# A change to a kernel

A Trainium2 kernel in Tile. Each change is traced through the code before it is run; then its result is given, and at the end why.

## The inputs

From the reference program:

~~~python
kernel_name = 'mk_conv_seq_d2_conv_nhwc128_c3e75e'
~~~

The reference program's inputs, by name, type and shape:

~~~text
x: float32 [8, 128, 128, 128]
L0_conv_w_qkv: float32 [128, 384]
L0_conv_w_out: float32 [128, 128]
L0_conv_b_out: float32 [128]
L0_conv_gamma: float32 [128]
L0_conv_beta: float32 [128]
L1_conv_Win: float32 [128, 512]
L1_conv_conv_w: float32 [256, 1, 3, 3]
L1_conv_conv_b: float32 [256]
L1_conv_Wxproj: float32 [256, 10]
L1_conv_dt_weight: float32 [4, 256, 8]
L1_conv_A_log: float32 [1024, 1]
L1_conv_D_param: float32 [1024]
L1_conv_dt_bias: float32 [1024]
L1_conv_gamma: float32 [256]
L1_conv_beta: float32 [256]
L1_conv_Wout: float32 [256, 128]
~~~

## The kernel

This version passes the check below. Lines that stand in the diff are not repeated here, as marked.

~~~python
from contextlib import ExitStack
import concourse.bass as bass
import concourse.tile as tile
from concourse import mybir
# ... lines 5 to 10 stand in the diff
PSUM = bass.MemoryType.PSUM
DRAM = bass.MemoryType.DRAM
P = 128
B = 8
H = W = 128
L = H * W
NH, HD = 4, 32
NC2 = 2
R = 8
K = 4
GW = 4
GN = GW * H
NG = W // GW
CH = 1024
CW = CH // H
NCH = L // CH
# ... lines 27 to 38 stand in the diff
            if 0 <= t - lag < n:
                stage(t - lag)
# ... lines 41 to 47 stand in the diff
    wp = ctx.enter_context(tc.tile_pool(name="l0w", bufs=3))
    sm = ctx.enter_context(tc.tile_pool(name="l0s", bufs=4))
    ps = ctx.enter_context(tc.tile_pool(name="l0p", bufs=7, space=PSUM))
    psc = ctx.enter_context(tc.tile_pool(name="l0pc", bufs=1, space=PSUM))
    ident = const.tile([P, P], F32, name="ident")
    make_identity(nc, ident)
    ones = const.tile([P, P], F32, name="ones")
    nc.vector.memset(ones, 1.0)
    half = const.tile([P, GW], F32, name="half")
# ... lines 57 to 62 stand in the diff
    for i in range(GW):
        nc.sync.dma_start(bb[:, i, :], b_out.to_broadcast([P, P]))
    gb = const.tile([P, 2], F32, name="gb")
    nc.sync.dma_start(gb[:, 0:1], gamma)
    nc.sync.dma_start(gb[:, 1:2], beta)
    mean = const.tile([P, 2], F32, name="mean")
    nc.vector.tensor_reduce(mean[:, 0:1], wo, AX.X, ALU.add)
    nc.vector.tensor_reduce(mean[:, 1:2], bb[:, 0, :], AX.X, ALU.add)
    nc.vector.tensor_scalar(mean, mean, 1.0 / P, None, ALU.mult)
    nc.vector.tensor_scalar(wo, wo, mean[:, 0:1], None, ALU.subtract)
    nc.vector.tensor_scalar(bb, bb, mean[:, 1:2], None, ALU.subtract)
    vts, ctxs = [], []
    for i in range(3):
        vt = const.tile([P, GW, P + 1], F32, name=f"vt{i}")
        nc.vector.memset(vt[:, :, P : P + 1], 1.0)
        vts.append(vt)
    for i in range(2):
        cn = const.tile([P, P], F32, name=f"ctxn{i}")
        nc.vector.memset(cn, 0.0)
        ctxs.append(cn)
    def load(b):
        x = xp.tile([P, W, H], F32, name="x")
        for i in range(8):
# ... lines 86 to 98 stand in the diff
        nc.vector.tensor_scalar(dg, ident, m, None, ALU.mult)
        pm = ps.tile([P, P], F32, name="pm", tag="ps")
        nc.tensor.matmul(pm, ones, dg, start=True, stop=True)
        mb = sm.tile([P, 1, P], F32, name="mb", bufs=2)
        nc.scalar.copy(mb[:, 0, :], pm)
        return mb
    def context(b, x, mb):
        pc = psc.tile([P, P + 1], F32, name="pc")
        eks = {}
        def project(g):
            xg = x[:, g * GW : (g + 1) * GW, :]
            pk = ps.tile([P, GW, P], F32, name="pkT", tag="ps")
            nc.tensor.matmul(pk, wq[:, P : 2 * P], xg, start=True, stop=True)
            pv = ps.tile([P, GW, P], F32, name="pvT", tag="ps")
            nc.tensor.matmul(pv, wq[:, 2 * P : 3 * P], xg, start=True, stop=True)
            eks[g] = ek = wp.tile([P, GW, P], F32, name="ek")
            nc.vector.tensor_tensor(ek, pk, mb.to_broadcast([P, GW, P]), ALU.subtract)
            nc.scalar.copy(vts[g % 3][:, :, 0:P], pv)
            nc.scalar.activation(ek, ek, AF.Exp)
        def add(g):
            ek = eks.pop(g)
            for i in range(GW):
                nc.tensor.matmul(
                    pc, ek[:, i, :], vts[g % 3][:, i, :],
                    start=(g == 0 and i == 0), stop=(g == NG - 1 and i == GW - 1),
                )
        pipeline(NG, deepest_first(project, add))
        rs = sm.tile([P, 1], F32, name="rs")
        nc.vector.reciprocal(rs, pc[:, P : P + 1])
        cn = ctxs[b % 2]
        for h in range(NH):
            s = slice(HD * h, HD * h + HD)
# ... lines 131 to 137 stand in the diff
            qm = sm.tile([P, GW * NH, 1], F32, name="qm")
            nc.vector.tensor_reduce(qm, pq, AX.X, ALU.max)
            qs[g] = q = wp.tile([P, GW * NH, HD], F32, name="q", bufs=4)
            nc.vector.tensor_tensor(q, pq, qm.to_broadcast([P, GW * NH, HD]), ALU.subtract)
            nc.scalar.activation(q, q, AF.Exp)
        def normalize(g):
            q = qs[g]
            t = sm.tile([P, GW * NH, 1], F32, name="qs")
            nc.vector.tensor_reduce(t, q, AX.X, ALU.add)
            nc.vector.reciprocal(t, t)
            nc.gpsimd.tensor_tensor(q, q, t.to_broadcast([P, GW * NH, HD]), ALU.mult)
        def through_wo(g):
            q = qs.pop(g).rearrange("p (w n) d -> p w (n d)", w=GW)
            pg = ps.tile([P, GW, P], F32, name="pg", tag="ps")
            for i in range(GW):
                nc.tensor.matmul(pg[:, i, :], q[:, i, :], wo, start=True, stop=True)
            gs[g] = gt = wp.tile([P, GW, P], F32, name="gt")
            nc.scalar.copy(gt, pg)
        def through_context(g):
            po = ps.tile([P, GW, P], F32, name="po", tag="ps")
            nc.tensor.matmul(po, cn, gs.pop(g), start=True, stop=True)
            os[g] = o = wp.tile([P, GW, P], F32, name="o", bufs=5)
            nc.vector.tensor_tensor(o, po, bb, ALU.add)
            vs[g] = sq = wp.tile([P, GW, P], F32, name="sq")
            nc.scalar.activation(sq, o, AF.Square)
        def variance(g):
            var = sm.tile([P, GW], F32, name="var")
            nc.vector.tensor_reduce(var, vs[g], AX.X, ALU.add)
            nc.gpsimd.tensor_scalar(var, var, 1.0 / P, EPS0, ALU.mult, ALU.add)
            vs[g] = rstd = sm.tile([P, GW, 1], F32, name="rstd")
            nc.gpsimd.tensor_tensor(rstd[:, :, 0], var, half, ALU.pow)
        def scale(g):
            o = os[g]
            nc.vector.tensor_tensor(o, o, vs.pop(g).to_broadcast([P, GW, P]), ALU.mult)
        def finish(g):
            o = os.pop(g)
# ... lines 174 to 200 stand in the diff
    io = ctx.enter_context(tc.tile_pool(name="l1i", bufs=2))
    wp = ctx.enter_context(tc.tile_pool(name="l1w", bufs=6))
    ps = ctx.enter_context(tc.tile_pool(name="l1p", bufs=4, space=PSUM))
    ident = const.tile([P, P], F32, name="ident1")
# ... lines 205 to 210 stand in the diff
    nc.sync.dma_start(cw, conv_w.rearrange("(c p) t -> p c t", p=P))
    cb = const.tile([P, NC2], F32, name="cb")
# ... lines 213 to 218 stand in the diff
        nc.gpsimd.memset(xb, 0.0)
        xbs.append(xb)
        xd = const.tile([P, CH], F32, name=f"xd{i}")
        nc.gpsimd.memset(xd, 0.0)
# ... lines 223 to 246 stand in the diff
            x1s[g] = t = io.tile([P, CH], F32, name="x1t", bufs=1)
            nc.sync.dma_start(t, x1[b][:, g * CH : g * CH + CH])
        def project(g):
            x = x1s.pop(g)
            xb = xbs[g % 2]
            for c in range(NC2):
                px = ps.tile([P, CW, H], F32, name="pxb", tag="ps")
                for hf in range(2):
                    nc.tensor.matmul(
                        px[:, hf * 4 : hf * 4 + 4, :], wi[:, c * P : c * P + P],
                        x[:, hf * 512 : hf * 512 + 512], start=True, stop=True,
                    )
                nc.scalar.copy(xb[:, c, 1 : CW + 1, 1 : H + 1], px)
            inner = slice(1, H + 1)
            if g == 0:
                nc.gpsimd.memset(xb[:, :, 0, :], 0.0)
            else:
                old = xbs[(g - 1) % 2]
                nc.scalar.copy(old[:, :, CW + 1, inner], xb[:, :, 1, inner])
# ... lines 266 to 281 stand in the diff
            accs[g] = []
            for c in range(NC2):
                acc = wp.tile([P, CW, H], F32, name="acc", tag="w")
                nc.scalar.activation(acc, at(g, c, 0, 0), AF.Copy, scale=cw[:, c, 4:5])
                for dh in (-1, 0, 1):
                    t = 3 * (dh + 1)
                    tap = io.tile([P, CW, H], F32, name="tap", bufs=3)
                    nc.scalar.activation(tap, at(g, c, -1, dh), AF.Copy, scale=cw[:, c, t : t + 1])
                    nc.gpsimd.tensor_tensor(acc, acc, tap, ALU.add)
                accs[g].append(acc)
        def conv_next(g):
            for c, acc in enumerate(accs[g]):
                for dw, dh in ((0, -1), (0, 1), (1, -1), (1, 0), (1, 1)):
                    t = 3 * (dh + 1) + dw + 1
                    nc.vector.scalar_tensor_tensor(
                        acc, at(g, c, dw, dh), cw[:, c, t : t + 1], acc, ALU.mult, ALU.add
                    )
        def finish(g):
# ... lines 300 to 310 stand in the diff
                nc.sync.dma_start(ubs[b, NAT, c][:, g * CH : g * CH + CH], ub)
        pipeline(
            NCH,
            [
                (0, load), (2, conv_back), (3, finish), (5, by_b),
# ... lines 316 to 378 stand in the diff
        nc.tensor.matmul(pb, bt, wg[:, c, :], start=(c == 0), stop=(c == NC2 - 1))
    bw = const.tile([P, P], F32, name="bw")
# ... lines 381 to 562 stand in the diff
    "L0_conv_gamma", "L0_conv_beta", "L1_conv_conv_b", "L1_conv_A_log", "L1_conv_D_param",
    "L1_conv_gamma", "L1_conv_beta",
)
def _laid_out(name, v):
    if name == "x":
        return v.transpose(0, 3, 2, 1)
    if name == "L1_conv_dt_weight":
        return v.transpose(0, 2, 1)
    if name == "L1_conv_conv_w":
        return v.reshape(v.shape[0], 9)
    if name in _ROWS:
        return v.reshape(1, -1)
    if name in _COLUMNS:
        return v.reshape(-1, 1)
    return v
def kernel(**inputs):
    import numpy as np
    import concourse.bacc as bacc
    from concourse.bass_utils import run_bass_kernel_spmd
    nc = bacc.Bacc("TRN2", target_bir_lowering=False, num_devices=1)
    arrays, args = {}, {}
    for name, v in inputs.items():
        v = np.ascontiguousarray(_laid_out(name, np.asarray(v)))
        arrays[f"in_{name}"] = v
        args[name] = nc.dram_tensor(f"in_{name}", v.shape, mybir.dt.from_np(v.dtype), kind="ExternalInput").ap()
    out = nc.dram_tensor("out_0", (B, H, W, P), F32, kind="ExternalOutput").ap()
    with tile.TileContext(nc) as tc:
        tile_kernel(tc, args, out)
    r = run_bass_kernel_spmd(nc, [arrays], core_ids=[0])
    return r.results[0]["out_0"]
~~~

## The check

Each version is built for the chip and then run in the instruction-level simulator with its race detector on. The run must end, and the outputs must be finite and agree with the reference within bounds. A version can fail by a data race, a semaphore race, a deadlock, NaN or inf, wrong values, a read of memory that it has not written, or a refusal by the build. The simulator fills memory that was never written with NaN and refuses most reads of bytes that still belong to an earlier tile. Tile gives a tile its slot at its first write; tiles of one tag take their slots in the order in which the code first writes them, while other ready work may be reordered; a deadlock over slots is found when the kernel is built.

## Change 1, to the kernel above

~~~diff
--- before.py
+++ after.py
@@ -5,6 +5,7 @@
 from concourse.masks import make_identity
 from concourse._compat import with_exitstack
 F32 = mybir.dt.float32
+BF16 = mybir.dt.bfloat16
 AF = mybir.ActivationFunctionType
 ALU = mybir.AluOpType
 AX = mybir.AxisListType
@@ -27,12 +28,11 @@
 EPS0 = 1e-3
 EPS1 = 1e-5
 NAT, TURN = 0, 1
-def load_exp_ln_tables(nc):
-    nc.scalar.add_instruction(
-        mybir.InstLoadActFuncSet(
-            name=nc.get_next_instruction_name(), act_func_set_id=6, engine=mybir.EngineType.Activation
-        )
-    )
+def split3(nc, parts, x):
+    for j in range(3):
+        nc.vector.tensor_copy(parts[j], x)
+        if j < 2:
+            nc.vector.tensor_tensor(x, x, parts[j], ALU.subtract)
 def pipeline(n, stages):
     for t in range(n + max(lag for lag, _ in stages)):
         for lag, stage in stages:
@@ -41,7 +41,7 @@
 def deepest_first(*stages):
     return [(i, s) for i, s in reversed(list(enumerate(stages)))]
 @with_exitstack
-def layer0(ctx: ExitStack, tc, xT, w_qkv, w_out, b_out, gamma, beta, x1):
+def layer0(ctx: ExitStack, tc, xT, w_qkv, w_out, b_out, gamma, beta, win, x1, zs):
     nc = tc.nc
     const = ctx.enter_context(tc.tile_pool(name="l0c", bufs=1))
     xp = ctx.enter_context(tc.tile_pool(name="l0x", bufs=2))
@@ -57,6 +57,8 @@
     nc.vector.memset(half, -0.5)
     wq = const.tile([P, 3 * P], F32, name="wq")
     nc.sync.dma_start(wq, w_qkv)
+    wz = const.tile([P, NC2 * P], F32, name="wz")
+    nc.sync.dma_start(wz, win[:, NC2 * P :])
     wo = const.tile([P, P], F32, name="wo")
     nc.sync.dma_start(wo, w_out)
     bb = const.tile([P, GW, P], F32, name="bb")
@@ -86,13 +88,26 @@
             s = slice(16 * i, 16 * i + 16)
             nc.sync.dma_start(x[:, s, :], xT[b, :, s, :])
         return x
-    def row_max(x):
+    def gate(b, x, g):
+        v = x.rearrange("p w h -> p h w") if b % K >= 2 else x
+        z = wp.tile([P, NC2, GW, P], F32, name="z", bufs=2)
+        for c in range(NC2):
+            pz = ps.tile([P, GW, P], F32, name="pz", tag="ps")
+            nc.tensor.matmul(
+                pz, wz[:, c * P : c * P + P], v[:, g * GW : (g + 1) * GW, :], start=True, stop=True
+            )
+            nc.scalar.activation(z[:, c], pz, AF.Silu)
+        dst = zs[b].rearrange("c p l -> p c l")[:, :, g * GN : g * GN + GN]
+        nc.sync.dma_start(dst, z.rearrange("p c w h -> p c (w h)"))
+    def row_max(x, gate_of):
         mx = sm.tile([P, NG], F32, name="mx", bufs=2)
         for g in range(NG):
             pk = ps.tile([P, GW, P], F32, name="pk", tag="ps")
             for i in range(GW):
                 nc.tensor.matmul(pk[:, i, :], x[:, g * GW + i, :], wq[:, P : 2 * P], start=True, stop=True)
             nc.vector.tensor_reduce(mx[:, g : g + 1], pk, AX.XY, ALU.max)
+            if gate_of:
+                gate(*gate_of, g)
         m = sm.tile([P, 1], F32, name="m")
         nc.vector.tensor_reduce(m, mx, AX.X, ALU.max)
         dg = sm.tile([P, P], F32, name="dg", bufs=2)
@@ -131,7 +146,7 @@
             nc.vector.tensor_scalar(cn[s, s], pc[s, s], rs[s, :], HD**-0.5, ALU.mult, ALU.mult)
         return cn
     def attend(b, x, cn):
-        qs, gs, os, vs, xs = {}, {}, {}, {}, {}
+        qs, gs, os, vs = {}, {}, {}, {}
         def query(g):
             pq = ps.tile([P, GW * NH, HD], F32, name="pq", tag="ps")
             nc.tensor.matmul(pq, wq[:, 0:P], x[:, g * GW : (g + 1) * GW, :], start=True, stop=True)
@@ -174,27 +189,28 @@
             pt = ps.tile([P, GW, P], F32, name="pt", tag="ps")
             for i in range(GW):
                 nc.tensor.transpose(pt[:, i, :], o[:, i, :], ident)
-            if g % 2 == 0:
-                xs[g // 2] = wp.tile([P, 2, GW, P], F32, name="x1t")
-            y = xs[g // 2][:, g % 2]
+            y = wp.tile([P, GW, P], F32, name="x1t")
             nc.scalar.activation(y, pt, AF.Identity, bias=gb[:, 1:2], scale=gb[:, 0:1])
-            nc.gpsimd.tensor_tensor(y, y, x[:, g * GW : (g + 1) * GW, :], ALU.add)
+            xg = x[:, g * GW : (g + 1) * GW, :]
+            nc.gpsimd.tensor_tensor(xg, y, xg, ALU.add)
             if g % 2 == 1:
-                t = xs.pop(g // 2).rearrange("p a w h -> p (a w h)")
+                t = x[:, (g - 1) * GW : (g + 1) * GW, :].rearrange("p w h -> p (w h)")
                 nc.sync.dma_start(x1[b][:, (g - 1) * GN : (g + 1) * GN], t)
         pipeline(
             NG,
             deepest_first(query, normalize, through_wo, through_context, variance, scale, finish),
         )
-    x = load(0)
+    x, before = load(0), None
     for b in range(B):
+        mb = row_max(x, before)
         nxt = load(b + 1) if b + 1 < B else None
-        mb = row_max(x)
         cn = context(b, x, mb)
         attend(b, x, cn)
-        x = nxt
+        x, before = nxt, (b, x)
+    for g in range(NG):
+        gate(*before, g)
 @with_exitstack
-def layer1_front(ctx: ExitStack, tc, x1, win, conv_w, conv_b, wxp, us, ubs, xds, zs):
+def layer1_front(ctx: ExitStack, tc, x1, win, conv_w, conv_b, wxp, d_par, ubs, xds, xps, gs):
     nc = tc.nc
     const = ctx.enter_context(tc.tile_pool(name="l1c", bufs=1))
     big = ctx.enter_context(tc.tile_pool(name="l1b", bufs=1))
@@ -205,6 +221,8 @@
     make_identity(nc, ident)
     bsel = const.tile([P, P], F32, name="bsel")
     nc.vector.tensor_copy(bsel, ident[:, R : R + 1].to_broadcast([P, P]))
+    one3 = const.tile([3, P], BF16, name="one3")
+    nc.vector.memset(one3, 1.0)
     wi = const.tile([P, 4 * P], F32, name="wi")
     nc.sync.dma_start(wi, win)
     cw = const.tile([P, NC2, 9], F32, name="cw")
@@ -213,6 +231,8 @@
     nc.sync.dma_start(cb, conv_b.rearrange("(c p) o -> p (c o)", p=P))
     wx = const.tile([P, NC2, R + 2], F32, name="wx")
     nc.sync.dma_start(wx, wxp.rearrange("(c p) r -> p c r", p=P))
+    sd = const.tile([P, K, NC2], F32, name="sd")
+    nc.sync.dma_start(sd, d_par.rearrange("(k c p) o -> p k (c o)", p=P, c=NC2))
     xbs, xdt = [], []
     for i in range(2):
         xb = const.tile([P, NC2, CW + 2, H + 2], F32, name=f"xb{i}")
@@ -223,24 +243,6 @@
         xdt.append(xd)
     ures = big.tile([P, NC2, L], F32, name="ures")
     uturn = ures.rearrange("p c (w h) -> p c h w", h=H)
-    def rows(b, order, i, u):
-        px = ps.tile([P, CH], F32, name="px", tag="ps")
-        for hf in range(2):
-            for c in range(NC2):
-                nc.tensor.matmul(
-                    px[0 : R + 2, hf * 512 : hf * 512 + 512], wx[:, c, :], u(c, hf),
-                    start=(c == 0), stop=(c == NC2 - 1),
-                )
-        xd = xdt[i % 2]
-        nc.scalar.copy(xd[0 : R + 2, :], px[0 : R + 2, :])
-        nc.sync.dma_start(xds[b, order, :, i * CH : i * CH + CH], xd[0 : R + 2, :])
-        return xd
-    def spread(xd):
-        pb = ps.tile([P, CH], F32, name="pb", tag="ps")
-        for hf in range(2):
-            s = slice(hf * 512, hf * 512 + 512)
-            nc.tensor.matmul(pb[:, s], bsel, xd[:, s], start=True, stop=True)
-        return pb
     def natural(b):
         x1s, xd, accs = {}, {}, {}
         def load(g):
@@ -266,16 +268,6 @@
                 nc.scalar.copy(xb[:, :, 0, inner], old[:, :, CW, inner])
             if g == NCH - 1:
                 nc.gpsimd.memset(xb[:, :, CW + 1, :], 0.0)
-            for c in range(NC2):
-                pz = ps.tile([P, CH], F32, name="pz", tag="ps")
-                for hf in range(2):
-                    s = slice(hf * 512, hf * 512 + 512)
-                    nc.tensor.matmul(
-                        pz[:, s], wi[:, (2 + c) * P : (3 + c) * P], x[:, s], start=True, stop=True
-                    )
-                    z = io.tile([P, 512], F32, name="z")
-                    nc.scalar.activation(z, pz[:, s], AF.Silu)
-                    nc.sync.dma_start(zs[b, c][:, g * CH + hf * 512 : g * CH + hf * 512 + 512], z)
         def at(g, c, dw, dh):
             return xbs[g % 2][:, c, 1 + dw : 1 + dw + CW, 1 + dh : 1 + dh + H]
         def conv_back(g):
@@ -300,11 +292,22 @@
             for c, acc in enumerate(accs.pop(g)):
                 u = ures[:, c, g * CH : g * CH + CH]
                 nc.scalar.activation(u, acc.rearrange("p w h -> p (w h)"), AF.Silu, bias=cb[:, c : c + 1])
-                nc.sync.dma_start(us[b, NAT, c][:, g * CH : g * CH + CH], u)
         def by_rows(g):
-            xd[g] = rows(b, NAT, g, lambda c, hf: ures[:, c, g * CH + hf * 512 : g * CH + hf * 512 + 512])
+            px = ps.tile([P, CH], F32, name="px", tag="ps")
+            for hf in range(2):
+                s = slice(hf * 512, hf * 512 + 512)
+                for c in range(NC2):
+                    u = ures[:, c, g * CH + hf * 512 : g * CH + hf * 512 + 512]
+                    nc.tensor.matmul(px[0 : R + 2, s], wx[:, c, :], u, start=(c == 0), stop=(c == NC2 - 1))
+            xd[g] = t = xdt[g % 2]
+            nc.scalar.copy(t[0 : R + 2, :], px[0 : R + 2, :])
+            nc.sync.dma_start(xds[b][:, g * CH : g * CH + CH], t[0 : R + 2, :])
         def by_b(g):
-            pb = spread(xd.pop(g))
+            t = xd.pop(g)
+            pb = ps.tile([P, CH], F32, name="pb", tag="ps")
+            for hf in range(2):
+                s = slice(hf * 512, hf * 512 + 512)
+                nc.tensor.matmul(pb[:, s], bsel, t[:, s], start=True, stop=True)
             for c in range(NC2):
                 ub = wp.tile([P, CH], F32, name="ub", tag="w")
                 nc.vector.tensor_tensor(ub, ures[:, c, g * CH : g * CH + CH], pb, ALU.mult)
@@ -316,63 +319,116 @@
                 (1, project), (4, by_rows), (2, conv_next),
             ],
         )
+    def split(b):
+        half = (R + 2) // 2
+        for i in range(2):
+            r = slice(i * half, i * half + half)
+            x = wp.tile([P, half, H], F32, name="xw", tag="w")
+            nc.sync.dma_start(x, xds[b].rearrange("r (w h) -> w r h", h=H)[:, r, :])
+            pt = ps.tile([P, half, P], F32, name="ptx", tag="ps")
+            for j in range(half):
+                nc.tensor.transpose(pt[:, j, :], x[:, j, :], ident)
+            y = wp.tile([P, half, W], F32, name="xh", tag="w")
+            nc.scalar.copy(y, pt)
+            for order, v in ((TURN, y), (NAT, x)):
+                q = io.tile([P, 3, half, P], BF16, name="parts", tag="tap", bufs=3)
+                split3(nc, [q[:, j] for j in range(3)], v)
+                dst = xps[b, order].rearrange("j r (a e) -> a j r e", e=P)
+                for j in range(3):
+                    nc.sync.dma_start(dst[:, j, r, :], q[:, j])
     def turned(b):
-        xd = {}
-        def part(i, c, hf=None):
-            if hf is None:
-                return uturn[:, c, i * CW : i * CW + CW, :]
-            return uturn[:, c, i * CW + hf * 4 : i * CW + hf * 4 + 4, :]
-        def by_rows(i):
-            xd[i] = rows(b, TURN, i, lambda c, hf: part(i, c, hf))
+        g, s = b % 2, b // 2
+        def uf(c, i):
+            m = NCH - 1 - i if s % 2 == 1 else i
+            if s >= 2:
+                v = uturn[:, c, m * CW : m * CW + CW, :]
+            else:
+                v = ures[:, c, m * CH : m * CH + CH].rearrange("p (a b) -> p a b", b=H)
+            return v[:, ::-1, ::-1] if s % 2 == 1 else v
+        def sums(i):
             for c in range(NC2):
-                ut = wp.tile([P, CW, W], F32, name="ut", tag="w")
-                (nc.scalar.copy if c else nc.vector.tensor_copy)(ut, part(i, c))
-                nc.sync.dma_start(us[b, TURN, c][:, i * CH : i * CH + CH], ut.rearrange("p h w -> p (h w)"))
+                t = wp.tile([P, CW, H], F32, name="g", tag="w")
+                d = sd[:, s, c : c + 1]
+                dst = gs[g, c][:, i * CH : i * CH + CH].rearrange("p (a b) -> p a b", b=H)
+                if s == 0:
+                    nc.scalar.activation(t, uf(c, i), AF.Copy, scale=d)
+                else:
+                    nc.sync.dma_start(t, dst)
+                    nc.vector.scalar_tensor_tensor(t, uf(c, i), d, t, ALU.mult, ALU.add)
+                nc.sync.dma_start(dst, t)
         def by_b(i):
-            pb = spread(xd.pop(i))
+            br = io.tile([3, CH], BF16, name="br", tag="z")
+            nc.sync.dma_start(br, xps[b, TURN, :, R, i * CH : i * CH + CH])
+            pb = ps.tile([P, CW, W], F32, name="pbt", tag="ps")
+            for hf in range(2):
+                nc.tensor.matmul(
+                    pb[:, hf * 4 : hf * 4 + 4, :], one3, br[:, hf * 512 : hf * 512 + 512],
+                    start=True, stop=True,
+                )
             for c in range(NC2):
                 ub = wp.tile([P, CW, W], F32, name="ubt", tag="w")
-                nc.vector.tensor_tensor(ub, part(i, c), pb.rearrange("p (h w) -> p h w", w=W), ALU.mult)
+                nc.vector.tensor_tensor(ub, uturn[:, c, i * CW : i * CW + CW, :], pb, ALU.mult)
                 nc.sync.dma_start(ubs[b, TURN, c][:, i * CH : i * CH + CH], ub.rearrange("p h w -> p (h w)"))
-        pipeline(NCH, deepest_first(by_rows, by_b))
+        split(b)
+        for i in range(NCH):
+            sums(i)
+        for i in range(NCH):
+            by_b(i)
     for b in range(B):
         natural(b)
         turned(b)
 @with_exitstack
-def layer1_scan(ctx: ExitStack, tc, us, ubs, xds, zs, dtw, dtb, a_log, d_par, gamma, beta, w_out, out):
+def layer1_scan(ctx: ExitStack, tc, ubs, xps, zs, gs, dtw, dtb, a_log, gamma, beta, w_out, out):
     nc = tc.nc
     const = ctx.enter_context(tc.tile_pool(name="l2c", bufs=1))
     big = ctx.enter_context(tc.tile_pool(name="l2b", bufs=1))
     wp = ctx.enter_context(tc.tile_pool(name="l2w", bufs=3))
-    op = ctx.enter_context(tc.tile_pool(name="l2o", bufs=1))
     sm = ctx.enter_context(tc.tile_pool(name="l2s", bufs=4))
-    pd = ctx.enter_context(tc.tile_pool(name="l2pd", bufs=2, space=PSUM))
-    pe = ctx.enter_context(tc.tile_pool(name="l2pe", bufs=2, space=PSUM))
+    px = ctx.enter_context(tc.tile_pool(name="l2px", bufs=3, space=PSUM))
+    pe = ctx.enter_context(tc.tile_pool(name="l2pe", bufs=1, space=PSUM))
+    dram = ctx.enter_context(tc.tile_pool(name="l2d", bufs=1, space=DRAM))
     tc.strict_bb_all_engine_barrier()
-    load_exp_ln_tables(nc)
     sa = const.tile([P, K, NC2], F32, name="sa")
     nc.sync.dma_start(sa, a_log.rearrange("(k c p) o -> p k (c o)", p=P, c=NC2))
     nc.scalar.activation(sa, sa, AF.Exp)
     nc.vector.tensor_scalar(sa, sa, -1.0, None, ALU.mult)
-    sd = const.tile([P, K, NC2], F32, name="sd")
-    nc.sync.dma_start(sd, d_par.rearrange("(k c p) o -> p k (c o)", p=P, c=NC2))
+    D2 = 2 * P
+    wparts = dram.tile([3, R, K, D2], BF16, name="wparts")
+    bparts = dram.tile([3, K, D2], BF16, name="bparts")
+    for dst, src, rows in ((wparts, dtw.rearrange("k r d -> r k d"), R), (bparts, dtb.rearrange("o (k d) -> o k d", d=D2), 1)):
+        x = wp.tile([rows, K, D2], F32, name="w32", tag="sp", bufs=5)
+        nc.sync.dma_start(x, src)
+        q = wp.tile([rows, 3, K, D2], BF16, name="w16", tag="ub", bufs=4)
+        split3(nc, [q[:, j] for j in range(3)], x)
+        for j in range(3):
+            if rows == 1:
+                nc.sync.dma_start(dst[j : j + 1], q[:, j])
+            else:
+                nc.sync.dma_start(dst[j], q[:, j])
+    NR = 9 * R
     half = const.tile([P, GW], F32, name="half2")
     nc.vector.memset(half, -0.5)
     rws, dws = [], []
+    for i in range(3):
+        t = const.tile([P, CH], BF16, name=f"rows{i}")
+        nc.gpsimd.memset(t, 0.0)
+        nc.gpsimd.memset(t[64:96, :], 1.0)
+        rws.append(t)
     for i in range(2):
-        t = const.tile([P, CH], F32, name=f"rows{i}")
-        nc.gpsimd.memset(t, 0.0)
-        nc.gpsimd.memset(t[0 : R + 1, :], 1.0)
-        rws.append(t)
-        t = const.tile([P, 2 * P], F32, name=f"dtw{i}")
+        t = const.tile([P, D2], BF16, name=f"dtw{i}")
         nc.gpsimd.memset(t, 0.0)
         dws.append(t)
+    csel = const.tile([P, P], BF16, name="csel")
+    nc.gpsimd.memset(csel, 0.0)
+    nc.gpsimd.memset(csel[96:99, :], 1.0)
     wg = const.tile([P, NC2, P], F32, name="wg")
     nc.sync.dma_start(wg, w_out.rearrange("(c p) m -> p c m", p=P))
     gb = const.tile([P, 2, NC2], F32, name="gb2")
     nc.sync.dma_start(gb[:, 0, :], gamma.rearrange("(c p) o -> p (c o)", p=P))
     nc.sync.dma_start(gb[:, 1, :], beta.rearrange("(c p) o -> p (c o)", p=P))
-    pb = pe.tile([P, P], F32, name="pbw", tag="pm")
+    mean = const.tile([P, P], F32, name="mean2")
+    nc.vector.memset(mean, 1.0 / (NC2 * P))
+    pb = pe.tile([P, P], F32, name="pbw", tag="pt")
     for c in range(NC2):
         bt = sm.tile([P, P], F32, name="bt", bufs=1)
         nc.vector.tensor_copy(bt, gb[:, 1, c : c + 1].to_broadcast([P, P]))
@@ -381,182 +437,229 @@
     nc.vector.tensor_copy(bw, pb)
     for c in range(NC2):
         nc.vector.tensor_scalar(wg[:, c, :], wg[:, c, :], gb[:, 0, c : c + 1], None, ALU.mult)
-    mean = const.tile([P, P], F32, name="mean2")
-    nc.vector.memset(mean, 1.0 / (NC2 * P))
+    pb = pe.tile([P, P], F32, name="pbm", tag="pt")
+    for c in range(NC2):
+        nc.tensor.matmul(pb, mean, wg[:, c, :], start=(c == 0), stop=(c == NC2 - 1))
+    for c in range(NC2):
+        nc.vector.tensor_tensor(wg[:, c, :], wg[:, c, :], pb, ALU.subtract)
     y = big.tile([P, NC2, L], F32, name="y")
     yturn = y.rearrange("p c (w h) -> p c h w", h=H)
-    n_dw = 0
     class Slot:
-        def __init__(self, o, s, first):
-            nonlocal n_dw
-            self.o, self.s, self.first = o, s, first
+        def __init__(self, n, o, s):
+            self.o, self.s = o, s
             self.b, self.k = o // 4 + 2 * s, o % 4
             self.back = self.k % 2 == 1
             self.order = NAT if self.k >= 2 else TURN
             self.dt_image, dt_dir = 2 * self.k + self.b // 4, self.b % 4
             self.dt_order = NAT if dt_dir >= 2 else TURN
             self.dt_turned_back = self.back != (dt_dir % 2 == 1)
-            self.y_turned_back = self.back != (s % 2 == 1)
-            self.y_order = NAT if s >= 2 else TURN
-            self.dw = dws[n_dw % 2]
-            n_dw += 1
-            self.state = [None, None]
+            self.y_turned = (self.order == TURN) != (s >= 2)
+            self.y_back = s % 2 == 1
+            self.dw = dws[n % 2]
         def weights(self):
-            nc.sync.dma_start(self.dw[0:R, :], dtw[self.k])
-            nc.sync.dma_start(self.dw[R : R + 1, :], dtb[:, self.s * 2 * P : (self.s + 1) * 2 * P])
+            w = self.dw
+            for i in range(3):
+                for j in range(3):
+                    at = 24 * j + 8 * i
+                    nc.sync.dma_start(w[at : at + R, :], wparts[j, :, self.k, :])
+            nc.sync.dma_start(w[NR : NR + 3, :], bparts[:, self.s, :])
         def at(self, i):
             return NCH - 1 - i if self.back else i
-        def y_at(self, c, i):
-            m = self.at(i)
-            if self.y_turned_back:
-                m = NCH - 1 - m
-            if self.y_order == NAT:
-                v = y[:, c, m * CH : m * CH + CH].rearrange("p (a b) -> p a b", b=H)
+        def y_at(self, i, hf):
+            m = 2 * self.at(i) + hf
+            if self.y_back:
+                m = 2 * NCH - 1 - m
+            if self.y_turned:
+                v = yturn[:, :, m * GW : m * GW + GW, :]
             else:
-                v = yturn[:, c, m * CW : m * CW + CW, :]
-            return v[:, ::-1, ::-1] if self.y_turned_back else v
+                v = y[:, :, m * GN : m * GN + GN].rearrange("p c (a b) -> p c a b", b=H)
+            return v[:, :, ::-1, ::-1] if self.y_back else v
     units = []
     for o in range(B):
-        slots = [2, 0, 1, 3] if o % 2 == 0 else [3, 0, 1, 2]
-        for n, s in enumerate(slots):
-            sl = Slot(o, s, n == 0)
-            units += [(sl, i, c) for i in range(NCH) for c in range(NC2)]
-    ut, ubt, sp, da, xs, cs, pds = {}, {}, {}, {}, {}, {}, {}
+        for s in ([3, 0, 1, 2] if o % 4 < 2 else [1, 2, 3, 0]):
+            sl = Slot(len(units) // NCH, o, s)
+            units += [(sl, i) for i in range(NCH)]
+    ubt, sp, da, st = {}, {}, {}, {}
+    def fill_y(o, m):
+        nc.sync.dma_start(y[:, :, m * CH : m * CH + CH], gs[o // 4].rearrange("c p l -> p c l")[:, :, m * CH : m * CH + CH])
     def load(n):
-        sl, i, c = units[n]
+        sl, i = units[n]
         m = sl.at(i)
-        if c == 0:
-            if i == 0:
-                sl.weights()
-            rw = rws[(n // 2) % 2]
-            md = NCH - 1 - m if sl.dt_turned_back else m
-            nc.sync.dma_start(rw[0:R, :], xds[sl.dt_image, sl.dt_order, 0:R, md * CH : md * CH + CH])
-            cs[n // 2] = cm = wp.tile([P, CH], F32, name="cm", tag="c", bufs=2)
-            row = xds[sl.b, sl.order, R + 1 : R + 2, m * CH : m * CH + CH]
-            nc.sync.dma_start(cm, row.to_broadcast([P, CH]))
-        ut[n] = wp.tile([P, CH], F32, name="ut", tag="u", bufs=4)
-        nc.sync.dma_start(ut[n], us[sl.b, sl.order, c][:, m * CH : m * CH + CH])
-        ubt[n] = wp.tile([P, CH], F32, name="ubt", tag="ub", bufs=4)
-        nc.sync.dma_start(ubt[n], ubs[sl.b, sl.order, c][:, m * CH : m * CH + CH])
-    def delta(n):
-        sl, i, c = units[n]
-        rw = rws[(n // 2) % 2]
-        pds[n] = p = pd.tile([P, CH], F32, name="pd")
+        if i == 0:
+            sl.weights()
+        rw = rws[n % 3]
+        md = NCH - 1 - m if sl.dt_turned_back else m
+        for j in range(3):
+            src = xps[sl.dt_image, sl.dt_order, :, 0:R, md * CH : md * CH + CH]
+            for q in range(3):
+                nc.sync.dma_start(rw[24 * j + 8 * q : 24 * j + 8 * q + 8, :], src[q])
+        nc.sync.dma_start(rw[96:99, :], xps[sl.b, sl.order, :, R + 1, m * CH : m * CH + CH])
+        ubt[n] = wp.tile([P, NC2, CH], F32, name="ubt", tag="ub", bufs=4)
+        nc.sync.dma_start(ubt[n], ubs[sl.b, sl.order].rearrange("c p l -> p c l")[:, :, m * CH : m * CH + CH])
+    def delta(n, c):
+        sl, i = units[n]
+        rw = rws[n % 3]
+        da[n, c] = p = px.tile([P, CH], F32, name="px")
         for hf in range(2):
             if sl.dt_turned_back:
                 src = rw[:, (1 - hf) * 512 : (1 - hf) * 512 + 512][:, ::-1]
             else:
                 src = rw[:, hf * 512 : hf * 512 + 512]
             nc.tensor.matmul(p[:, hf * 512 : hf * 512 + 512], sl.dw[:, c * P : c * P + P], src, start=True, stop=True)
-        sp[n] = t = wp.tile([P, CH], F32, name="sp", tag="sp")
-        nc.scalar.activation(t, p, AF.Abs)
-        nc.scalar.activation(t, t, AF.Exp, scale=-1.0)
-        nc.scalar.activation(t, t, AF.Ln, bias=1.0)
-    def decay(n):
-        sl, i, c = units[n]
-        t = sp[n]
-        nc.vector.scalar_tensor_tensor(t, pds.pop(n), 0.0, t, ALU.max, ALU.add)
-        da[n] = d = wp.tile([P, CH], F32, name="da", tag="da")
-        nc.scalar.activation(d, t, AF.Exp, scale=sa[:, sl.s, c : c + 1])
-        nc.gpsimd.tensor_tensor(ubt[n], ubt[n], t, ALU.mult)
-    def scan(n):
-        sl, i, c = units[n]
-        x, e = da.pop(n), ubt.pop(n)
-        start = 0.0 if i == 0 else sl.state[c]
+        sp[n, c] = t = wp.tile([P, CH], F32, name="sp", tag="sp", bufs=5)
+        nc.scalar.activation(t, p, AF.Softplus)
+    def decay(n, c):
+        sl, i = units[n]
+        nc.scalar.activation(da[n, c], sp.pop((n, c)), AF.Exp, scale=sa[:, sl.s, c : c + 1])
+    def weigh(n, c):
+        nc.gpsimd.tensor_tensor(ubt[n][:, c, :], ubt[n][:, c, :], sp[n, c], ALU.mult)
+    def scan(n, c):
+        sl, i = units[n]
+        x, e = da.pop((n, c)), ubt[n][:, c, :]
+        start = 0.0 if i == 0 else st[n - 1][:, c : c + 1]
         if sl.back:
-            nc.vector.tensor_tensor_scan(x[:, ::-1], x[:, ::-1], e[:, ::-1], start, ALU.mult, ALU.add)
+            nc.vector.tensor_tensor_scan(e[:, ::-1], x[:, ::-1], e[:, ::-1], start, ALU.mult, ALU.add)
         else:
-            nc.vector.tensor_tensor_scan(x, x, e, start, ALU.mult, ALU.add)
-        xs[n] = x
-    def emit(n):
-        sl, i, c = units[n]
-        x, t, u = xs.pop(n), sp.pop(n), ut.pop(n)
+            nc.vector.tensor_tensor_scan(e, x, e, start, ALU.mult, ALU.add)
+    def state(n):
+        sl, i = units[n]
+        st.pop(n - 1, None)
         if i < NCH - 1:
-            sl.state[c] = st = sm.tile([P, 1], F32, name="state")
-            nc.scalar.copy(st, x[:, 0:1] if sl.back else x[:, CH - 1 : CH])
-        nc.vector.tensor_tensor(t, x, cs[n // 2], ALU.mult)
-        d = sd[:, sl.s, c : c + 1]
-        t3, u3 = (v.rearrange("p (a b) -> p a b", b=H) for v in (t, u))
-        if sl.first:
-            nc.vector.scalar_tensor_tensor(sl.y_at(c, i), u3, d, t3, ALU.mult, ALU.add)
-        else:
-            nc.vector.scalar_tensor_tensor(t, u, d, t, ALU.mult, ALU.add)
-            nc.gpsimd.tensor_tensor(sl.y_at(c, i), sl.y_at(c, i), t3, ALU.add)
-    pms, pos = {}, {}
+            st[n] = t = sm.tile([P, NC2], F32, name="state")
+            nc.vector.tensor_copy(t, ubt[n][:, :, 0 if sl.back else CH - 1])
+    cps = {}
+    def spread(n, hf):
+        cps[n, hf] = p = pe.tile([P, 1, GN], F32, name="pc")
+        nc.tensor.matmul(p[:, 0, :], csel, rws[n % 3][:, hf * 512 : hf * 512 + 512], start=True, stop=True)
+    def emit(n, hf):
+        h = ubt[n][:, :, hf * 512 : hf * 512 + 512]
+        nc.vector.tensor_tensor(h, h, cps.pop((n, hf)).to_broadcast([P, NC2, GN]), ALU.mult)
+    def add(n, hf):
+        sl, i = units[n]
+        h = ubt[n][:, :, hf * 512 : hf * 512 + 512].rearrange("p c (a b) -> p c a b", b=H)
+        v = sl.y_at(i, hf)
+        for c in range(NC2):
+            nc.gpsimd.tensor_tensor(v[:, c], v[:, c], h[:, c], ALU.add)
+        if hf == 1:
+            ubt.pop(n)
+    zt, sqs, rst = {}, {}, {}
+    def fetch(o, m):
+        zt[m] = z = wp.tile([P, NC2, GN], F32, name="z", bufs=2)
+        mz = 2 * NCH - 1 - m if o % 2 == 1 else m
+        nc.sync.dma_start(z, zs[o].rearrange("c p l -> p c l")[:, :, mz * GN : mz * GN + GN])
     def gate(o, m):
+        z = zt[m]
         ym = y[:, :, m * GN : m * GN + GN]
-        z = wp.tile([P, NC2, GN], F32, name="z", tag="u", bufs=4)
-        nc.sync.dma_start(z, zs[o].rearrange("c p l -> p c l")[:, :, m * GN : m * GN + GN])
-        nc.vector.tensor_tensor(ym, ym, z, ALU.mult)
-        pms[m] = pm = pe.tile([P, 1, GN], F32, name="pm")
-        for c in range(NC2):
-            nc.tensor.matmul(pm[:, 0, :], mean, ym[:, c, :], start=(c == 0), stop=(c == NC2 - 1))
-    def centre(o, m):
-        ym = y[:, :, m * GN : m * GN + GN]
-        pm = pms[m]
-        nc.vector.tensor_tensor(ym, ym, pm.to_broadcast([P, NC2, GN]), ALU.subtract)
-        sq = wp.tile([P, NC2, GN], F32, name="sq", tag="ub", bufs=4)
-        nc.scalar.activation(sq, ym, AF.Square)
-        pos[m] = po = pe.tile([P, GW, P], F32, name="po")
+        if o % 2 == 1:
+            ym = ym[:, :, ::-1]
+        nc.vector.tensor_tensor(z, ym, z, ALU.mult)
+        sqs[m] = sq = wp.tile([P, NC2, GN], F32, name="sq", bufs=1)
+        nc.scalar.activation(sq, z, AF.Square)
+        last = m % 2 == (0 if (o % 4) in (1, 3) else 1)
+        if last and o + 1 < B:
+            fill_y(o + 1, m // 2)
+    def moments(o, m):
+        z, sq = zt[m], sqs.pop(m)
+        pm = pe.tile([P, GW, 2], F32, name="pm", tag="pt")
+        for w in range(GW):
+            s = slice(w * H, w * H + H)
+            for j, v in ((0, z), (1, sq)):
+                for c in range(NC2):
+                    nc.tensor.matmul(pm[:, w, j : j + 1], v[:, c, s], mean[:, 0:1], start=(c == 0), stop=(c == NC2 - 1))
+        mv = sm.tile([P, GW, 2], F32, name="mv")
+        nc.vector.tensor_copy(mv, pm)
+        rst[m] = rstd = sm.tile([P, GW], F32, name="rstd")
+        nc.vector.tensor_tensor(rstd, mv[:, :, 0], mv[:, :, 0], ALU.mult)
+        nc.vector.tensor_tensor(rstd, mv[:, :, 1], rstd, ALU.subtract)
+        nc.vector.tensor_scalar(rstd, rstd, 0.0, EPS1, ALU.max, ALU.add)
+        nc.gpsimd.tensor_tensor(rstd, rstd, half, ALU.pow)
+    def project(o, m):
+        z = zt.pop(m)
+        po = pe.tile([P, GW, P], F32, name="po", tag="pt")
         for w in range(GW):
             s = slice(w * H, w * H + H)
             for c in range(NC2):
-                nc.tensor.matmul(po[:, w, :], ym[:, c, s], wg[:, c, :], start=(c == 0), stop=(c == NC2 - 1))
-        for w in range(GW):
-            s = slice(w * H, w * H + H)
-            for c in range(NC2):
-                nc.tensor.matmul(pm[:, 0, w : w + 1], sq[:, c, s], mean[:, 0:1], start=(c == 0), stop=(c == NC2 - 1))
-    def project(o, m):
-        rstd = sm.tile([P, GW], F32, name="rstd")
-        nc.vector.tensor_scalar(rstd, pms.pop(m)[:, 0, 0:GW], EPS1, None, ALU.add)
-        nc.gpsimd.tensor_tensor(rstd, rstd, half, ALU.pow)
-        po = pos.pop(m)
-        r = op.tile([P, GW, P], F32, name="r")
+                nc.tensor.matmul(po[:, w, :], z[:, c, s], wg[:, c, :], start=(c == 0), stop=(c == NC2 - 1))
+        rstd = rst.pop(m)
+        r = wp.tile([P, GW, P], F32, name="r", bufs=1)
         for w in range(GW):
             nc.vector.scalar_tensor_tensor(r[:, w, :], po[:, w, :], rstd[:, w : w + 1], bw, ALU.mult, ALU.add)
-        nc.sync.dma_start(out[o][:, m * GW : m * GW + GW, :], r)
+        mz = 2 * NCH - 1 - m if o % 2 == 1 else m
+        s = slice(mz * GW, mz * GW + GW)
+        dst = out[o].rearrange("a e c -> e a c") if o % 4 >= 2 else out[o]
+        nc.sync.dma_start(dst[:, s, :], r)
     after = {}
-    per = NCH * NC2
     for o in range(B):
-        last = (o * K + K - 1) * per
+        last = (o * K + K - 1) * NCH
         for j in range(2 * NCH):
-            m = 2 * NCH - 1 - j if o % 2 == 0 else j
-            for n, stage in enumerate((gate, centre, project)):
-                after.setdefault(last + 4 + 7 * j // 4 + n, []).append((stage, o, m))
-    n_units = len(units)
-    for t in range(n_units + 80):
-        for stage, o, m in reversed(after.pop(t - 3, [])):
-            stage(o, m)
-        if 0 <= t - 3 < n_units:
-            scan(t - 3)
-        if 0 <= t - 2 < n_units:
-            decay(t - 2)
-        if 0 <= t - 3 < n_units:
-            emit(t - 3)
-        if 0 <= t - 1 < n_units:
-            delta(t - 1)
-        if t < n_units:
-            load(t)
-    assert not after
+            m = 2 * NCH - 1 - j if o % 2 == 1 else j
+            for lag, stage in enumerate((fetch, gate, moments, project)):
+                after.setdefault(last + 2 + 7 * j // 8 + lag, []).append((stage, o, m))
+    for m in range(NCH):
+        fill_y(0, NCH - 1 - m)
+    N = len(units)
+    load(0)
+    load(1)
+    for c in range(NC2):
+        delta(0, c)
+    for c in range(NC2):
+        weigh(0, c)
+    for n in range(N + 24):
+        if n + 2 < N:
+            load(n + 2)
+        tail = after.pop(n, [])
+        for stage, o, m in reversed(tail):
+            if stage is not gate:
+                stage(o, m)
+        if n < N:
+            for c in range(NC2):
+                decay(n, c)
+        if n + 1 < N:
+            delta(n + 1, 0)
+        if n < N:
+            scan(n, 0)
+        if n + 1 < N:
+            delta(n + 1, 1)
+        if 1 <= n <= N:
+            add(n - 1, 0)
+            emit(n - 1, 1)
+        if n < N:
+            spread(n, 0)
+            scan(n, 1)
+            state(n)
+        if n + 1 < N:
+            weigh(n + 1, 0)
+        if 1 <= n <= N:
+            add(n - 1, 1)
+        for stage, o, m in tail:
+            if stage is gate:
+                stage(o, m)
+        if n + 1 < N:
+            weigh(n + 1, 1)
+        if n < N:
+            emit(n, 0)
+            spread(n, 1)
+    assert not after and not ubt and not zt
 @with_exitstack
 def tile_kernel(ctx: ExitStack, tc, a, out):
     dram = ctx.enter_context(tc.tile_pool(name="dram", bufs=1, space=DRAM))
     x1 = dram.tile([B, P, L], F32, name="x1")
-    us = dram.tile([B, 2, NC2, P, L], F32, name="us")
     ubs = dram.tile([B, 2, NC2, P, L], F32, name="ubs")
-    xds = dram.tile([B, 2, R + 2, L], F32, name="xds")
+    xds = dram.tile([B, R + 2, L], F32, name="xds")
+    xps = dram.tile([B, 2, 3, R + 2, L], BF16, name="xps")
     zs = dram.tile([B, NC2, P, L], F32, name="zs")
+    gs = dram.tile([2, NC2, P, L], F32, name="gs")
     layer0(
         tc, a["x"], a["L0_conv_w_qkv"], a["L0_conv_w_out"], a["L0_conv_b_out"],
-        a["L0_conv_gamma"], a["L0_conv_beta"], x1,
+        a["L0_conv_gamma"], a["L0_conv_beta"], a["L1_conv_Win"], x1, zs,
     )
     layer1_front(
         tc, x1, a["L1_conv_Win"], a["L1_conv_conv_w"], a["L1_conv_conv_b"], a["L1_conv_Wxproj"],
-        us, ubs, xds, zs,
+        a["L1_conv_D_param"], ubs, xds, xps, gs,
     )
     layer1_scan(
-        tc, us, ubs, xds, zs, a["L1_conv_dt_weight"], a["L1_conv_dt_bias"], a["L1_conv_A_log"],
-        a["L1_conv_D_param"], a["L1_conv_gamma"], a["L1_conv_beta"], a["L1_conv_Wout"], out,
+        tc, ubs, xps, zs, gs, a["L1_conv_dt_weight"], a["L1_conv_dt_bias"], a["L1_conv_A_log"],
+        a["L1_conv_gamma"], a["L1_conv_beta"], a["L1_conv_Wout"], out,
     )
 _ROWS = ("L0_conv_b_out", "L1_conv_dt_bias")
 _COLUMNS = (
~~~

### Trace

1. Hunks in order.
- Adds BF16; replaces the table load with `split3`.
- layer0: `wz`, `gate` (tag `z`, two bufs; `pz` in tag `ps`), x1 written back into `x`, `load(b + 1)` moved after `row_max`.
- layer1_front: `one3`, `sd`, `gs`, `split` writing `xps`, `by_b` from `br`; `us` gone.
- layer1_scan: pools `px` (new, 3) and `pe` (now 1, tags `pc` and `pt`), BF16 rows, PSUM `da`, `fill_y`, a four-stage tail fetch/gate/moments/project with `z` bufs=2.
- tile_kernel: DRAM tiles and arguments.

2. layer0: does the gate see the finished image? `finish` writes `xg = y + xg` after `query` read the same group, six lags earlier. `row_max(x, before)` at b=1 reads image 0, and only then does `load(2)` write a tile, taking image 0's slot. Image 7 is served by the closing loop `gate(*before, g)`. At most two x tiles are needed. Order closes.

3. layer0 space: x 131072, const about 13504, wp 51200, sm about 3328, total 199104 bytes. It fits. PSUM is 7+1 banks.

4. layer1_front space: ures 131072; const 512+512+256+2048+96+32+96+32+20800+8192=32576; io 4096+12288+4096; wp 24576. The total is 208704 against about 208 KiB (the Trainium skill's SBUF page gives about 208 KiB usable). It fits on the printed tiles; lines 266 to 281 are partly unseen.

5. `split`: are x and y both intact? `nc.scalar.copy(y, pt)` follows the transposes of x, and `split3` destroys y first and x second. `pt` is 5*512=2560 bytes, and each 512-byte transpose stays within one bank. The parts go to `xps[b, TURN]` with h outermost and NAT with w outermost. Right.

6. `sums`: image b serves g=b%2, s=b//2, which inverts `b = o//4 + 2*s`. b=0 and b=1 (s=0) write `gs` before b=2 reads it back. For s>=2 the turned view is used, and for odd s it is reversed. For k<2 and s<2, u in TURN order put through the turned y is u in natural layout; for k>=2 and s<2 it is linear to linear. The same `gs` suits every k.

7. y layout: y is turned for k>=2 and reversed for odd k. `y_turned = (TURN) != (s >= 2)` and `y_back = s odd` agree with that. The tail fetches `mz = 31 - m` for odd o, reverses ym and writes `out[o]` turned for o%4>=2, while layer0 stored zs turned for b%K>=2. Values agree.

8. Scan space: y 131072; wp sp 20480, ub 32768, z 8192, sq 4096, r 2048; const 32+32+6144+1024+256+1024+32+512+512=9568; sm 512+3*128=896. The sum is 209120, below about 208 KiB. PSUM: three px of 2 banks make 6, `pc` 1 and `pt` 1, so 8 banks.

9. Rows: dw rows 0..71 hold the nine products' weights and 72..74 the bias against ones; rows 96..98 of dw stay zero, and csel is one only there. All bytes of `rws` come from the memsets or the load. The `da` write by ScalarE into PSUM is fp32, which the PSUM page permits; the scan takes one PSUM tensor and one SBUF tensor, also permitted.

10. Slots in the main loop. ub: `load(n + 2)` with n-1, n and n+1 live makes 4 of 4, and n-1 is released by add in the same trip, which waits for none of the new load. px: (n,0), (n,1), (n+1,0), then `scan(n, 0)` frees one before (n+1,1). pc alternates spread, emit. These close.

11. `fill_y`: chunk c is filled at last+3+(14c+7)//8; c=15 gives last+30. The next image's first slot adds chunk 15 at last+32, in the same chunk direction. Chunk 0 is filled at last+3, added at last+17. Closed.

12. Do two `z` slots carry four stages? Offsets from base last+2 are `7 * j // 8`: j=0→0, 1→0, 2→1, 3→2, 4→3. Stages run at offset+0..3. The tail list is walked reversed.
- base+0: fetch(1), fetch(0). Both `z` slots are taken.
- base+1: fetch(2), which needs z(1) or z(0) released; later gate(1), gate(0).
- base+2: fetch(3), moments(1), moments(0); later gate(2).
- base+3: appended in order project(0), project(1), moments(2), gate(3), fetch(4); reversed this gives fetch(4), moments(2), project(1), project(0).

(Here the numbers are j; for o=0, m=j.)

13. Who releases a `z` slot? The last reader is `po` in project: `nc.tensor.matmul(po[:, w, :], z[:, c, s], ...)`. So z(2) needs the matmuls of project(1) or project(0). Those write `po`, tag `pt`, of which `pe` has one buffer. `pm` shares the tag: `pm = pe.tile([P, GW, 2], F32, name="pm", tag="pt")`. First writes within `pt` follow code order: pm(1), pm(0), pm(2), po(1), po(0).

14. The cycle: pm(2) reads `v = z(2)` and sq(2), made by gate(2), so it needs fetch(2); fetch(2) needs a `z` slot, so po(1) or po(0); po(1) may take `pt` only after pm(2) has held and released it. Could reordering rescue it? Other ready work may move, but the order within one tag may not. Nothing else releases z(0) or z(1). The cycle is closed.

15. Would it be spared with distinct offsets? With one j per trip, pm(j) precedes po(j-1) while z(j) only needs project(j-2), already earlier in `pt`; two slots are just enough. The doubled offset at j=0,1 (again at 8,9, at 16,17 and at 24,25) breaks that, so the fault is met at the very first image, o=0, around trip 53.

16. Weighing: layouts, spaces and operands close as far as printed. The remaining fault is the slot cycle between `z` (2) and `pt` (1), static in the code order and independent of timing. The forecast is that the build will report a deadlock before any simulation. The doubt is only in how strictly the order inside `pt` is kept.

Verdict before the run: it deadlocks (chance of passing: 14 in 100).

### Result

The version deadlocked.

~~~text
DeadlockException: Deadlock detected!
Tile pm_29941 (needed by I-29942, InstMatmult from kernel.py::568) is waiting for a slot of tag 'pt' of pool 'l2pe' (bufs=1); all of that tag's slots are held by pm_29917.
Tile sq_29896 (needed by I-29897, InstActivation from kernel.py::557) is waiting for a slot of tag 'sq' (without tag= or offset=, a tile's tag is its name) of pool 'l2w' (bufs=1); all of that tag's slots are held by sq_29893.
Tile z_29866 (needed by I-29867, InstDMACopy from kernel.py::549) is waiting for a slot of tag 'z' (without tag= or offset=, a tile's tag is its name) of pool 'l2w' (bufs=2); all of that tag's slots are held by z_29822, z_29824.
Tile ubt_31286 (needed by I-31287, InstDMACopy from kernel.py::498) is waiting for a slot of tag 'ub' of pool 'l2w' (bufs=4); all of that tag's slots are held by ubt_30921, ubt_31003, ubt_31090, ubt_31178.
Tile pc_31543 (needed by I-31544, InstMatmult from kernel.py::533) is waiting for a slot of tag 'pc' (without tag= or offset=, a tile's tag is its name) of pool 'l2pe' (bufs=1); all of that tag's slots are held by pc_31529.
Tile px_31521 (needed by I-31522, InstMatmult from kernel.py::508) is waiting for a slot of tag 'px' (without tag= or offset=, a tile's tag is its name) of pool 'l2px' (bufs=3); all of that tag's slots are held by px_31431, px_31437, px_31515.
If the tiles on a line above must be live at the same time, raise bufs= for their tag or give some of them another tag.
  line 692, in kernel: with tile.TileContext(nc) as tc:
~~~

## Trying a fix

By instruction count, pm_29917 is moments(1) and pm_29941 moments(0), since `reversed(tail)` runs pairs backwards. The gates run forwards: sq_29893 is gate(0), sq_29896 gate(1). pm(1) took `pt` with its z products and waits for sq(1); sq(1) needs the one `sq` slot, which sq(0) keeps until moments(0) gets `pt`. Step 12 had the gates backwards; the z/pt cycle of steps 13 and 14 stands as well. ubt, px and pc queue behind. A repair must run every stage by ascending j, older projects before newer moments; the unreversed list does. More buffers would not fit SBUF and PSUM. The patch also puts all z groups of pm's bank before its sq groups.

~~~diff
--- before.py
+++ after.py
@@ -562,7 +562,7 @@
         z, sq = zt[m], sqs.pop(m)
         pm = pe.tile([P, GW, 2], F32, name="pm", tag="pt")
-        for w in range(GW):
-            s = slice(w * H, w * H + H)
-            for j, v in ((0, z), (1, sq)):
+        for j, v in ((0, z), (1, sq)):
+            for w in range(GW):
+                s = slice(w * H, w * H + H)
                 for c in range(NC2):
                     nc.tensor.matmul(pm[:, w, j : j + 1], v[:, c, s], mean[:, 0:1], start=(c == 0), stop=(c == NC2 - 1))
@@ -609,5 +609,5 @@
             load(n + 2)
         tail = after.pop(n, [])
-        for stage, o, m in reversed(tail):
+        for stage, o, m in tail:
             if stage is not gate:
                 stage(o, m)
~~~

At the first pair `pt` now takes pm(0), pm(1), po(0), po(1), pm(2), while `sq` takes 0, 1, 2. Each tile waits only for tiles earlier in those orders, and z(2) gets a slot after po(0). The later doubled offsets follow the same pattern. No space total or trip number changes, so gates still precede the next image's adds. The remaining risk is a value or race fault that the deadlock hid, since nothing was simulated. Chance of passing: 77 in 100.

The patched version passed the check.

The run confirms that the deadlock is gone and that the simulator meets no later fault; the patched version was not run on a chip. The patch cures the lock and keeps the change, but newer moments now queue behind older projects in `pt`. The loop swap was not tested alone. The loop swap was not needed for the groups: the two matmuls of each group are adjacent in both loop orders. "A repair must run every stage by ascending j" is too strong: by the slot rule the moments must follow the order of the gates, and z(2) needs only one older project before pm(2) in `pt`.

## Why change 1 failed

The deciding rule is the check's own: a slot is given at first write, and tiles of one tag are first written in code order. A tile placed first in a single-slot tag therefore may not need data whose slot only a later tile of that tag can release. Before the change `7 * j // 4` never gave one value twice, `sq` shared the four slots of `ub`, and `pm` and `po` were separate tags.

On a chip. The build stops while the instructions are being ordered, so no program exists and nothing reaches a chip.

The trace in hindsight. The outcome was right, by a cause that was not the first. Steps 12 and 13 decided it: the doubled offset and the order "pm(1), pm(0), pm(2), po(1), po(0)" are correct.

Step 16, "The remaining fault is the slot cycle between `z` (2) and `pt` (1)", is false: `sq` (1) and `pt` (1) already lock between moments(1) and moments(0), at trip 52, one earlier than step 15's "around trip 53".

Step 12, "later gate(1), gate(0)", is false: that loop is not reversed, so gate(0) comes first. Step 4, "lines 266 to 281 are partly unseen", is false too: the diff prints all sixteen of them.

The `z`/`pt` ring of step 14 holds in the code too, but was not run separately. The patched version lacks it with the two `z` slots unchanged: the project of part j-2 now precedes pm(j) in `pt`, also at the doubled offsets.

To carry over. When pipelined stages share tags, above all when one trip can hold two items, write out the first-write order of every tag that can run full, with one slot or several. Check that no tile waits for a slot whose release needs a tile that stands behind it in a full tag.
